# Gated tanh recurrence followed by a sign-weight feed-forward block, both normalised

A Trainium2 kernel in raw Bass, and a series of changes to it. Each change is traced through the code, then its result is given.

Each sequence is cut into chunks that run side by side as 128 columns, and each chunk is walked in NB blocks of four steps. Sweep 0 runs the last 40 steps of every chunk to guess the next chunk's starting state; sweep 1 runs the whole chunk, and a comparison against `GUESS_TOLERANCE` decides whether the branch under `differ` replays it. During the sweeps the Tensor engine transposes x into `bank[0]` to `bank[3]`, forms input products in `bank[4]` and `bank[5]` and scan products in `bank[6]` and `bank[7]`, while the Vector engine copies results to `xT` and `hu` and the Scalar engine applies tanh. A software-pipelined loop over blocks then mixes with the gate, normalises, runs the feed-forward products and normalises again, leaving rows in `gT` for the sync engine to store. Only counted semaphores order the five engine programs.

## The inputs

The reference program's inputs, by name, type and shape:

~~~text
L0_attn_x: float32 [2, 4096, 256]
L0_attn_W_in: float32 [256, 64]
L0_attn_b_in: float32 [64]
L0_attn_W_gate: float32 [256, 256]
L0_attn_b_gate: float32 [256]
L0_attn_A: float32 [64, 64]
L0_attn_Bm: float32 [64, 64]
L0_attn_C: float32 [256, 64]
L0_attn_D: float32 [256, 64]
L0_attn_W_out: float32 [256, 256]
L0_attn_b_out: float32 [256]
L0_ffn_w1: float32 [1024, 256]
L0_ffn_b1: float32 [1024]
L0_ffn_w2: float32 [256, 1024]
L0_ffn_b2: float32 [256]
~~~

## The kernel

This version passes the check below. Parts that the changes do not touch are left out, as marked.

~~~python
from contextlib import ExitStack
import concourse.bass as bass
from concourse import mybir
F32 = mybir.dt.float32
F16 = mybir.dt.float16
F32R = mybir.dt.float32r
I32 = mybir.dt.int32
ALU = mybir.AluOpType
ACT = mybir.ActivationFunctionType
AX = mybir.AxisListType
P = 128
STEPS = 4
RING = 3
WARM = 40
LN_EPS = 1e-5
GUESS_TOLERANCE = 2.0 ** -18
X_SCALE = 1024.0
TOP = 2.0 ** 14
EXPONENT_BITS = 0x7F800000
def gated_rnn_ffn(nc, x, W_in, b_in, W_gate, b_gate, A, Bm, C, D, W_out, b_out, w1, b1, w2, b2, out):
    BATCH, T, DM = x.shape
    NS = A.shape[0]
    H = w1.shape[0]
    KD = DM // P
    HC = H // P
    CHUNKS = P // BATCH
    L = T // CHUNKS
    NB = L // STEPS
    N = STEPS * P
    T0 = L - WARM
    B0 = T0 // STEPS
    LATE = 5
    GATED = NB - LATE
    PREP = 10
# ... lines 35 to 38 left out
    with ExitStack() as ctx:
        def sb(name, shape, dt=F32):
            return ctx.enter_context(nc.sbuf_tensor(name, shape, dt))
        def sem(name):
            return ctx.enter_context(nc.semaphore(name))
# ... lines 44 to 67 left out
        with nc.sbuf_tensor("neg_w1", [P, HC, DM], F16) as neg_w1, nc.sbuf_tensor("x_load", [P, STEPS, DM], F32) as x_load:
# ... lines 69 to 78 left out
        bank = [ctx.enter_context(nc.psum_tensor(f"bank{i}", [P, N], F32)) for i in range(8)]
# ... lines 80 to 148 left out
        s_st = sem("out_stored")
        def xrow_buf(slot):
            return gT[:, slot].rearrange("p k n -> p (k n)").rearrange("p (s d) -> p s d", d=DM)
        def rows_of(buf, n):
            return buf[:, n].rearrange("p k n -> p (k n)").rearrange("p (s d) -> p s d", d=DM)
        x1T = xT[:, :, :, :].rearrange("p b k n -> p b (k n)").bitcast(F16).rearrange(
            "p b (h s k r) -> p b h s k r", h=2, s=STEPS, k=KD)
        STAGED = 4
# ... lines 157 to 177 left out
        def apart(eng):
            eng.wait_ge(s_const, 3)
        block = ctx.enter_context(nc.Block())
        @block.sync
        def _(sp):
            for s in range(STEPS):
                sp.dma_start(xrow_buf(0)[:, s, :], x_rows[:, T0 + s, :]).then_inc(s_x0[s], 16)
            for o in range(1, RING):
                sp.dma_start(xrow_buf(o), x_rows[:, T0 + o * STEPS:T0 + (o + 1) * STEPS, :]).then_inc(s_xin[o], 16)
            with sp.Fori(0, (NB - 1 - B0) // RING - 1) as i:
                for q in range(RING):
                    sp.wait_ge(s_xt, i * (RING * STEPS) + (q + 1) * STEPS)
                    sp.dma_start(xrow_buf(q), x_rows[:, bass.ds(i * (RING * STEPS) + (T0 + (RING + q) * STEPS), STEPS), :]
                                 ).then_inc(s_xin[q], 16)
            for o in range(NB - B0 - 1, NB):
                block_o = (B0 + o) % NB
                sp.wait_ge(s_xt, (o - RING + 1) * STEPS)
                sp.dma_start(xrow_buf(o % RING), x_rows[:, block_o * STEPS:(block_o + 1) * STEPS, :]
                             ).then_inc(s_xin[o % RING], 16)
            sp.dma_start(w1_stage, w1.rearrange("(p j) d -> p j d", j=HC)).then_inc(s_w12, 16)
            sp.dma_start(w2_stage, w2.rearrange("(k p) h -> p k h", p=P)).then_inc(s_w12, 16)
            sp.dma_start(x_load[:, :, :], x_rows[:, 0:STEPS, :]).then_inc(s_xl, 16)
            for n in range(1, 4):
                sp.wait_ge(s_omm, n * 2)
                sp.dma_start(x_load[:, :, :], x_rows[:, n * STEPS:(n + 1) * STEPS, :]).then_inc(s_xl, 16)
            with sp.Fori(0, NB - 4) as i:
                sp.wait_ge(s_or, i + 1)
                sp.dma_start(out_rows[:, bass.ds(i * STEPS, STEPS), :], rows_of(gT, i)).then_inc(s_st, 16)
                sp.wait_ge(s_omm, i * 2 + 8)
                sp.dma_start(x_load[:, :, :], x_rows[:, bass.ds((i + 4) * STEPS, STEPS), :]).then_inc(s_xl, 16)
            for n in range(NB - 4, NB - 1):
                sp.wait_ge(s_or, n + 1)
                sp.dma_start(out_rows[:, n * STEPS:(n + 1) * STEPS, :], rows_of(gT, n)).then_inc(s_st, 16)
            for done, pair in enumerate((1, 0)):
                sp.wait_ge(s_or, NB + done)
                at = L - STEPS + 2 * pair
                sp.dma_start(out_rows[:, at:at + 2, :], rows_of(gT, NB - 1)[:, 2 * pair:2 * pair + 2, :]).then_inc(s_st, 16)
            sp.wait_ge(s_st, 16 * (NB + 1))
        @block.gpsimd
        def _(pool):
            pool.memset(ident[:, :], 0.0).then_inc(s_ident, 1)
            pool.memset(hu[0:NS, 0, :], 0.0).then_inc(s_h0, 1)
            pool.memset(hu[0:NS, T0, :], 0.0).then_inc(s_h, 1)
            pool.memset(w_in[:, :, 0:NS], 0.0).then_inc(s_h0, 1)
            pool.memset(neg_half[:, :], -0.5).then_inc(s_const, 1)
            pool.wait_ge(s_ident, 1)
            pool.affine_select(out=ident[:, :], in_=ident[:, :], compare_op=ALU.not_equal, fill=1.0, base=0,
                               pattern=[[-1, P]], channel_multiplier=1).then_inc(s_const, 1)
            pool.wait_ge(s_const, 2)
            pool.tensor_copy(ident16[:, :], ident[:, :]).then_inc(s_const, 1)
# ... lines 228 to 233 left out
            def align(n, steps):
                for step in steps:
                    apart(pool)
                    pool.wait_ge(s_shift, n * STEPS + step)
                    pool.tensor_copy(hu[0:NS, bass.ds(n * STEPS + step, 1), :],
                                     hu[0:NS, bass.ds(n * STEPS + step + 1, 1), :]).then_inc(s_shift, 1)
            def mix(n):
                for m in range(KD):
                    apart(pool)
                    pool.wait_ge(s_t, n * KD + m + 1)
                    pool.tensor_tensor(gT[:, n, m, :], gT[:, n, m, :], xT[:, n, m, :], ALU.subtract).then_inc(s_ys, 1)
            def add_bias(n):
                apart(pool)
                pool.wait_ge(s_xl, n * 16 + 16)
                pool.tensor_tensor(x1_rows[:, :, :], x_load[:, :, :],
                                   half_b_out[:, None, :].broadcast_to([P, STEPS, DM]), ALU.add).then_inc(s_xb, 1)
            def residual(n):
                apart(pool)
                pool.wait_ge(s_x1, n * 2 + 2)
                pool.tensor_tensor(rows_of(gT, n), x1_rows[:, :, :],
                                   b2_row[:, None, :].broadcast_to([P, STEPS, DM]), ALU.add).then_inc(s_x1b, 1)
            def second_sum(n):
                apart(pool)
                pool.wait_ge(s_fin, n * 2 + 2)
                pool.wait_ge(s_x1b, n + 1)
                pool.tensor_tensor(rows_of(gT, n), fin[:, :, :], rows_of(gT, n), ALU.add).then_inc(s_r2, 1)
            def first_rstd(n, pair):
                apart(pool)
                pool.wait_ge(s_v1, n * 2 + pair + 1)
                pool.tensor_tensor(rstd[:, 0, 2 * pair:2 * pair + 2], rstd[:, 0, 2 * pair:2 * pair + 2],
                                   neg_half[:, 0:2], ALU.pow).then_inc(s_rs1, 1)
            def second_rstd(n):
                apart(pool)
                pool.wait_ge(s_v2, n + 1)
                pool.tensor_tensor(rstd[:, 1, :], rstd[:, 1, :], neg_half[:, :], ALU.pow).then_inc(s_rs2, 1)
            def iteration(n, stage_y, stage_a, final, align_next=True):
                if stage_y:
                    mix(n + 2)
                if final:
                    second_sum(n - 1)
                if stage_y and align_next:
                    align(n + 3, range(STEPS - 1))
                if stage_a:
                    first_rstd(n + 1, 0)
                if stage_y and align_next:
                    align(n + 3, (STEPS - 1,))
                if stage_a:
                    first_rstd(n + 1, 1)
                    residual(n + 1)
                if final:
                    second_rstd(n - 1)
                if stage_y:
                    apart(pool)
                    pool.wait_ge(s_x1t, n * 2 + 4)
                    pool.wait_ge(s_x1b, n + 2)
                    add_bias(n + 2)
            pool.wait_ge(s_const, 3)
            pool.wait_ge(s_done, 1)
            pool.wait_ge(s_hb, 1)
            add_bias(0)
            mix(0)
            for pair in range(2):
                first_rstd(0, pair)
            mix(1)
            pool.wait_ge(s_x1t, 2)
            pool.wait_ge(s_x1b, 1)
            add_bias(1)
            iteration(0, True, True, False)
            with pool.Fori(1, NB - 3) as i:
                iteration(i, True, True, True)
            iteration(NB - 3, True, True, True, align_next=False)
            iteration(NB - 2, False, True, True)
            iteration(NB - 1, False, False, True)
            pool.wait_ge(s_fin, NB * 2 - 1)
            pool.wait_ge(s_x1b, NB)
            last = rows_of(gT, NB - 1)
            pool.tensor_tensor(last[:, 0:2, :], fin[:, 0:2, :], last[:, 0:2, :], ALU.add).then_inc(s_r2, 1)
            for done, pair in enumerate((1, 0)):
                tiles = slice(2 * pair, 2 * pair + 2)
                pool.wait_ge(s_v2, NB + done)
                pool.tensor_tensor(rstd[:, 1, tiles], rstd[:, 1, tiles], neg_half[:, 0:2], ALU.pow).then_inc(s_rs2, 1)
        @block.scalar
        def _(act):
            act.dma_start(w_in[:, :, NS:P], W_in.rearrange("(k p) s -> p k s", p=P)).then_inc(s_win, 16)
            act.dma_start(b_in_col[NS:P, :], b_in.rearrange("(s a) -> s a", a=1)).then_inc(s_bin, 16)
            act.dma_start(w_rec[0:NS, :], A).then_inc(s_wrec, 16)
            act.dma_start(w_rec[NS:P, :], Bm).then_inc(s_wrec, 16)
            act.dma_start(w_gate[:, :, :], W_gate.rearrange("(k p) m -> p k m", p=P)).then_inc(s_wb, 16)
            act.dma_start(b_gate_col[:, :], b_gate.rearrange("(k p) -> p k", p=P),
                          allow_slow_non_contiguous=True).then_inc(s_wb, 16)
            act.wait_ge(s_const, 3)
            nc.scalar.activation(small[0:1, 28:29], ident[0:1, 0:1], ACT.Sigmoid)
            with act.Fori(B0, NB) as j:
                for s in range(STEPS):
                    act.wait_ge(s_scan, j * STEPS + (s + 1 - T0))
                    nc.scalar.activation(hu[0:NS, bass.ds(j * STEPS + s + 1, 1), :],
                                         bank[6 + s % 2][0:NS, None, 0:P], ACT.Tanh).then_inc(s_h, 1)
            def gate(j, m):
                act.wait_ge(s_gmm, j * KD + m + 1)
                nc.scalar.activation(gT[:, j, m, :], bank[m][:, :], ACT.Sigmoid,
                                     bias=b_gate_col[:, m:m + 1]).then_inc(s_g, 1)
            def sweep1_block(j, second, first):
                for s in range(STEPS):
                    act.wait_ge(s_scan, j * STEPS + (WARM + s + 1))
                    nc.scalar.activation(hu[0:NS, bass.ds(j * STEPS + s + 1, 1), :],
                                         bank[6 + s % 2][0:NS, None, 0:P], ACT.Tanh).then_inc(s_h, 1)
                    if s == 0 and second is not None:
                        gate(second, 1)
                    if s == 2 and first is not None:
                        gate(first, 0)
# ... lines 344 to 356 left out
            with act.If(differ):
                with act.Fori(0, CHUNKS) as r:
                    with act.Fori(0, L // 2) as j:
                        for s in range(2):
                            act.wait_ge(s_rscan, r * L + j * 2 + s + 1)
                            nc.scalar.activation(hu[0:NS, bass.ds(j * 2 + s + 1, 1), :],
                                                 bank[6 + s][0:NS, None, 0:P], ACT.Tanh).then_inc(s_rh, 1)
            def ys_high(n, m, first=False):
                act.wait_ge(s_ys, n * KD + m + 1)
                if m == 0 and not first:
                    act.wait_ge(s_omm, n * 2)
                nc.scalar.activation(ys_hi[:, m, :], gT[:, n, m, :], ACT.Copy).then_inc(s_yhi, 1)
            def x1_hi(n, pair):
                act.wait_ge(s_x1t, n * 2 + pair + 1)
                nc.scalar.activation(
                    x1T[:, n, 0, 2 * pair:2 * pair + 2].rearrange("p s k r -> p (s k r)"),
                    bank[6 + pair][:, :], ACT.Copy, scale=X_SCALE).then_inc(s_xhi, 1)
            def iteration(n, stage_y, stage_a, first=False):
                for c in range(HC):
                    act.wait_ge(s_f1, n * HC + c + 1)
                    if not (first and c < 2):
                        act.wait_ge(s_hlo, n * HC + c - 1)
                    nc.scalar.activation(g32[:, c % 2, :], bank[4 + c % 2][:, :], ACT.Gelu, bias=b1_col[:, c:c + 1],
                                         scale=alpha1[:, c:c + 1]).then_inc(s_gelu, 1)
                    act.wait_ge(s_gelu, n * HC + c + 1)
                    if not (first and c < 3):
                        act.wait_ge(s_f2, n * HC + c - 2 if c >= 3 else n * HC + (-1, 0, 0)[c])
                    nc.scalar.activation(hid[:, c % 3, 0, :], g32[:, c % 2, :], ACT.Copy,
                                         scale=hid_scale[:, 0:1]).then_inc(s_hhi, 1)
                    if stage_y and c == 2:
                        for m in range(KD):
                            ys_high(n + 2, m)
                    if stage_a and c in (5, 6):
                        x1_hi(n + 1, c - 5)
# ... lines 391 to 408 left out
        def _(pe):
            def transpose_step(o, s, slot, wait_bank=True):
                if wait_bank:
                    pe.wait_ge(s_xtr, o * STEPS - STEPS + s + 1)
                for k in range(KD):
                    done = nc.tensor.transpose(bank[s][:, k * P:(k + 1) * P],
                                               xrow_buf(slot)[:, s, k * P:(k + 1) * P], ident[:, :])
                done.then_inc(s_xt, 1)
            def u_part(o, j, half, k, wait_bank=True):
                if k == 0:
                    pe.wait_ge(s_xtr, o * STEPS + 2 * half + 2)
                    if wait_bank:
                        pe.wait_ge(s_u, o * 2 - 2 + half + 1)
                done = nc.tensor.matmul(bank[4 + half][:, 0:N // 2], w_in[:, k, :],
                                        xT[:, j, k, half * (N // 2):(half + 1) * (N // 2)],
                                        start=(k == 0), stop=(k == KD - 1))
                if k == KD - 1:
                    done.then_inc(s_umm, 1)
            def scan_step(t, parity, done_sem):
                nc.tensor.matmul(bank[6 + parity][0:NS, 0:P], w_rec[:, :], hu[:, t, :],
                                 start=True, stop=True).then_inc(done_sem, 1)
            def arrived(o):
                return 16 * (o // RING + (1 if o % RING else 0))
            def feed(s, o, j, slot, slot2, loads2):
                if s == 0:
                    for tile in range(1, STEPS):
                        transpose_step(o, tile, slot)
                if s == 1:
                    u_part(o, j, 0, 0)
                if s == 2:
                    u_part(o, j, 0, 1)
                    u_part(o, j, 1, 0)
                if s == 3:
                    u_part(o, j, 1, 1)
                    if slot2 is not None:
                        pe.wait_ge(s_xin[slot2], loads2)
                        transpose_step(o + 1, 0, slot2)
            def keep_warm(products):
                for i in range(products):
                    nc.tensor.matmul(bank[7][:, 0:P], hu[0:NS, 0, :], hu[0:NS, 0, :], start=True, stop=True)
            pe.wait_ge(s_h0, 1)
            keep_warm(6)
            pe.wait_ge(s_const, 2)
            for half in range(2):
                for s in (2 * half, 2 * half + 1):
                    pe.wait_ge(s_x0[s], 16)
                    transpose_step(0, s, 0, wait_bank=False)
                    keep_warm(1)
                keep_warm(1)
                if half == 0:
                    pe.wait_ge(s_win, 16)
                    pe.wait_ge(s_h0, 2)
                for k in range(KD):
                    u_part(0, B0, half, k, wait_bank=False)
            pe.wait_ge(s_xin[1], arrived(1))
            transpose_step(1, 0, 1)
            pe.wait_ge(s_wrec, 32)
            def sweep0_block(o, q, nxt, loads2):
                j = o + B0
                for s in range(STEPS):
                    pe.wait_ge(s_u, o * 2 + s // 2 + 1)
                    pe.wait_ge(s_h, o * STEPS + s + 1)
                    scan_step(j * STEPS + s, s % 2, s_scan)
                    feed(s, o + 1, nxt, (q + 1) % RING, (q + 2) % RING, loads2)
            with pe.Fori(0, (NB - 1 - B0) // RING) as i:
                for q in range(RING):
                    sweep0_block(i * RING + q, q, i * RING + (q + 1 + B0), i * 16 + arrived(q + 2))
            sweep0_block(NB - 1 - B0, (NB - 1 - B0) % RING, 0, arrived(NB - 1 - B0 + 2))
            def gate_product(j, m, k, first=False):
                if k == 0 and not first:
                    pe.wait_ge(s_g, j * KD - KD + m + 1)
                done = nc.tensor.matmul(bank[m][:, :], w_gate[:, k, m * P:(m + 1) * P], xT[:, j, k, :],
                                        start=(k == 0), stop=(k == KD - 1))
                if k == KD - 1:
                    done.then_inc(s_gmm, 1)
            def gate_block(j):
                for m in range(KD):
                    for k in range(KD):
                        gate_product(j, m, k)
            pe.wait_ge(s_guess, 1)
            def sweep1_step(j, s):
                pe.wait_ge(s_h, j * STEPS + (1 + WARM + s))
                scan_step(j * STEPS + s, s % 2, s_scan)
            for j in range(B0 - 1):
                o = NB - B0 + 1 + j
                for s in range(STEPS):
                    pe.wait_ge(s_u, (o - 1) * 2 + s // 2 + 1)
                    sweep1_step(j, s)
                    feed(s, o, j + 1, o % RING, (o + 1) % RING if o + 1 < NB else None, arrived(o + 1))
            pe.wait_ge(s_wb, 32)
            for s in range(STEPS):
                pe.wait_ge(s_u, (NB - 1) * 2 + s // 2 + 1)
                sweep1_step(B0 - 1, s)
                gate_product(0, s // 2, s % 2, first=True)
            def gated_block(j, beside=None):
                for s in range(STEPS):
                    sweep1_step(j, s)
                    gate_product(j - (B0 - 1), s // 2, s % 2)
                    if beside is not None:
                        beside(s)
            def prepare_signs(s):
                if s == 0:
                    pe.wait_ge(s_sgn, 2)
                    for k in range(KD):
                        for j in range(HC):
                            done = nc.tensor.transpose(bank[2 + k][:, :].bitcast(F16)[:, j * P:(j + 1) * P],
                                                       w1_sgn[:, j, k * P:(k + 1) * P], ident16[:, :])
                        done.then_inc(s_wtp, 1)
                if s == 1:
# ... lines 518 to 525 left out
            def prepare_rows(s):
                if s == 0:
# ... lines 528 to 538 left out
                    pe.wait_ge(s_wt, 3)
                    nc.tensor.transpose(bank[4][0:1, 0:P], bound_max, ident[:, :]).then_inc(s_mt, 1)
                if s == 2:
                    pe.wait_ge(s_m1, 1)
# ... lines 543 to 552 left out
            pe.wait_ge(s_cmp, 3)
            nc.tensor.matmul(bank[6][0:1, 0:1], gap_flag, ones[0:NS, 0:1], start=True, stop=True).then_inc(s_cnt, 1)
            gate_block(GATED + 1)
            pe.wait_ge(s_flag, 1)
            differ = pe.value_load(flag_i[0:1, 0:1], min_val=0, max_val=NS)
            with pe.If(differ):
                with pe.Fori(0, CHUNKS) as r:
                    with pe.Fori(0, L // 2) as j:
                        for s in range(2):
                            pe.wait_ge(s_rh, r * (L + 1) + j * 2 + s + 1)
                            scan_step(j * 2 + s, s, s_rscan)
            def y_products(n, first=False):
                pe.wait_ge(s_shift, n * STEPS + STEPS)
                for m in range(KD):
                    if not first:
                        pe.wait_ge(s_t, n * KD - KD + m + 1)
                    nc.tensor.matmul(bank[2 + m][:, :], cd_t[:, m * P:(m + 1) * P],
                                     hu[:, bass.ds(n * STEPS, STEPS), :].rearrange("p s r -> p (s r)"),
                                     start=True, stop=True).then_inc(s_ymm, 1)
            def out_products(n, pair, first=False):
                pe.wait_ge(s_ylo, n * KD + KD)
                if not first:
# ... lines 575 to 585 left out
            def x1_transposes(n, pair):
                pe.wait_ge(s_x1, n * 2 + pair + 1)
                for e in range(2):
                    for k in range(KD):
                        at = (e * KD + k) * P
                        done = nc.tensor.transpose(bank[6 + pair][:, at:at + P],
                                                   x1_rows[:, 2 * pair + e, k * P:(k + 1) * P], ident[:, :])
                done.then_inc(s_x1t, 1)
            def hidden(n, c, first=False):
                if c == 0:
                    pe.wait_ge(s_xlo, n * 2 + 2)
                if not (first and c < 2):
                    pe.wait_ge(s_gelu, n * HC + c - 1)
                for k in range(KD):
                    for part in range(2):
                        done = nc.tensor.matmul(bank[4 + c % 2][:, :], w1s[:, k, c * P:(c + 1) * P],
                                                x1T[:, n, part, :, k, :],
                                                start=(k == 0 and part == 0), stop=(k == KD - 1 and part == 1))
                done.then_inc(s_f1, 1)
            def ffn_out(n, c, first=False):
                pe.wait_ge(s_hlo, n * HC + c + 1)
                for tile in range(STEPS):
                    if c == 0 and not first and tile % 2 == 0:
                        pe.wait_ge(s_fin, n * 2 - 1 + tile // 2)
                    for part in range(2):
                        done = nc.tensor.matmul(bank[tile // 2][:, tile % 2 * DM:(tile % 2 + 1) * DM],
                                                hid[:, c % 3, part, tile * P:(tile + 1) * P],
                                                w2s[:, c, :], start=(c == 0 and part == 0 and tile % 2 == 0),
                                                stop=(c == HC - 1 and part == 1 and tile % 2 == 1))
                done.then_inc(s_f2, 1)
            def iteration(n, stage_y, stage_a, first=False):
                for c in range(HC):
                    hidden(n, c, first)
                    if c == 0:
                        if stage_y and not first:
                            y_products(n + 2)
                        if not first:
                            ffn_out(n - 1, HC - 1)
                    if stage_a and c in (1, 2):
                        out_products(n + 1, c - 1)
                    if c >= 2:
                        ffn_out(n, c - 2, first)
                    if stage_a and c in (5, 6):
                        x1_transposes(n + 1, c - 5)
                ffn_out(n, HC - 2)
# ... lines 631 to 646 left out
            iteration(NB - 2, False, True)
            iteration(NB - 1, False, False)
            ffn_out(NB - 1, HC - 1)
        @block.vector
        def _(dve):
            def x_out(o, j, s):
                dve.wait_ge(s_xt, o * STEPS + s + 1)
                nc.vector.tensor_copy(xT[:, j, :, s * P:(s + 1) * P],
                                      bank[s][:, 0:DM].rearrange("p (k r) -> p k r", k=KD)).then_inc(s_xtr, 1)
            def u_out(o, j, half):
                dve.wait_ge(s_umm, o * 2 + half + 1)
                nc.vector.tensor_scalar(
                    hu[NS:P, bass.ds(j * STEPS + half * 2, 2), :],
                    bank[4 + half][NS:P, 0:N // 2].rearrange("p (s r) -> p s r", r=P),
                    b_in_col[NS:P, :], None, ALU.add).then_inc(s_u, 1)
            x_out(0, B0, 0)
            x_out(0, B0, 1)
            dve.wait_ge(s_bin, 16)
            u_out(0, B0, 0)
            x_out(0, B0, 2)
            x_out(0, B0, 3)
            u_out(0, B0, 1)
            def take(o, j):
                for s in range(STEPS):
                    x_out(o, j, s)
                for half in range(2):
                    u_out(o, j, half)
            with dve.Fori(0, (NB - 1 - B0) // RING) as i:
                for q in range(1, RING + 1):
                    take(i * RING + q, i * RING + (B0 + q))
            take(NB - B0, 0)
            dve.wait_ge(s_h, 1 + WARM)
            nc.vector.tensor_copy(guess, end_state).then_inc(s_guess, 1)
            for j in range(1, B0):
                take(NB - B0 + j, j)
            dve.wait_ge(s_w12, 32)
            nc.vector.tensor_scalar(neg_w1[:, :, :], w1_stage, 0.0, None, ALU.is_lt)
            nc.vector.tensor_scalar(neg_w2, w2_stage, 0.0, None, ALU.is_lt)
            nc.vector.tensor_reduce(alpha1[:, :], w1_stage, AX.X, ALU.add, apply_absolute_value=True)
            nc.vector.tensor_reduce(alpha2[:, :], w2_stage, AX.X, ALU.add, apply_absolute_value=True).then_inc(s_prep, 1)
            dve.wait_ge(s_prep, 1)
            nc.vector.scalar_tensor_tensor(out=w1_sgn, in0=w1_stage, scalar=0.0, in1=neg_w1[:, :, :], op0=ALU.is_gt,
                                           op1=ALU.subtract).then_inc(s_sgn, 1)
            nc.vector.scalar_tensor_tensor(out=w2_sgn, in0=w2_stage, scalar=0.0, in1=neg_w2, op0=ALU.is_gt,
                                           op1=ALU.subtract).then_inc(s_sgn, 1)
            dve.wait_ge(s_wc, 96)
            nc.vector.tensor_copy(w_out_hi[:, :, :], w_out_stage).then_inc(s_wsplit, 1)
            dve.wait_ge(s_wsplit, 1)
            nc.vector.tensor_tensor(w_out_lo[:, :, :], w_out_stage, w_out_hi[:, :, :].bitcast(F32),
                                    ALU.subtract).then_inc(s_wsplit, 1)
# ... lines 697 to 704 left out
            dve.wait_ge(s_prep, 2)
            nc.vector.tensor_tensor(bound, alpha1[:, :], abs_b1, ALU.add).then_inc(s_prep, 1)
            dve.wait_ge(s_prep, 3)
            nc.vector.tensor_reduce(bound_max, bound, AX.X, ALU.max).then_inc(s_prep, 1)
            nc.vector.tensor_scalar(alpha1[:, :], alpha1[:, :], 1.0 / (DM * X_SCALE), None, ALU.mult).then_inc(s_prep, 1)
            def keep_x(j):
                dve.wait_ge(s_g, j * KD + KD)
                nc.vector.scalar_tensor_tensor(
                    out=xT[:, j].rearrange("p k n -> p (k n)"), in0=gT[:, j].rearrange("p k n -> p (k n)"),
                    scalar=-1.0, in1=xT[:, j].rearrange("p k n -> p (k n)"), op0=ALU.add,
                    op1=ALU.mult).then_inc(s_gx, 1)
            with dve.Fori(0, PREP - B0) as j:
                keep_x(j)
            for w in range(4):
# ... lines 719 to 722 left out
                else:
                    nc.vector.tensor_copy(w2s[:, (w - 2) * 4:(w - 1) * 4, :].rearrange("p j d -> p (j d)"),
                                          src).then_inc(s_wt, 1)
            nc.vector.tensor_scalar(half_b_out[:, :], half_b_out[:, :], 0.5, None, ALU.mult).then_inc(s_hb, 1)
            dve.wait_ge(s_cdp, 1)
            nc.vector.tensor_copy(cd_t[:, :], bank[2][:, 0:DM]).then_inc(s_cd, 1)
            dve.wait_ge(s_mt, 1)
            nc.vector.tensor_reduce(bound_all, bank[4][0:1, 0:P], AX.X, ALU.max).then_inc(s_m1, 1)
            dve.wait_ge(s_mb, 1)
            nc.vector.tensor_scalar(bound_pow, bank[5][:, 0:1], 2.0 ** -100, None, ALU.max).then_inc(s_prep, 1)
            dve.wait_ge(s_prep, 6)
            nc.vector.tensor_single_scalar(bound_pow.bitcast(I32), bound_pow.bitcast(I32), EXPONENT_BITS,
                                           ALU.bitwise_and).then_inc(s_prep, 1)
            dve.wait_ge(s_prep, 7)
            nc.vector.tensor_scalar(inv_scale, bound_pow, 1.0 / TOP, None, ALU.mult).then_inc(s_prep, 1)
            dve.wait_ge(s_prep, 8)
            nc.vector.reciprocal(hid_scale, inv_scale).then_inc(s_prep, 1)
            dve.wait_ge(s_a2p, 1)
            nc.vector.tensor_scalar(alpha2_row[:, :], bank[3][:, 0:DM], inv_scale, None, ALU.mult).then_inc(s_a2, 1)
            with dve.Fori(PREP - B0, GATED - 1) as j:
                keep_x(j)
# ... lines 744 to 747 left out
            dve.wait_ge(s_cmp, 2)
            nc.vector.tensor_scalar(gap_flag, gap_max, GUESS_TOLERANCE, None, ALU.is_gt).then_inc(s_cmp, 1)
            dve.wait_ge(s_cnt, 1)
            nc.vector.tensor_copy(flag_i[:, :], bank[6][0:1, 0:1]).then_inc(s_flag, 1)
# ... lines 752 to 761 left out
            def gate_y(n, m):
                dve.wait_ge(s_ymm, n * KD + m + 1)
                nc.vector.tensor_tensor(gT[:, n, m, :], bank[2 + m][:, :], gT[:, n, m, :], ALU.mult).then_inc(s_t, 1)
            def ys_low(n, m):
                dve.wait_ge(s_yhi, n * KD + m + 1)
                dve.wait_ge(s_xb, n + 1)
                nc.vector.tensor_tensor(ys_lo[:, m, :], gT[:, n, m, :], ys_hi[:, m, :].bitcast(F32),
                                        ALU.subtract).then_inc(s_ylo, 1)
            PER = 9
            def first_sum(n, pair):
                dve.wait_ge(s_omm, n * 2 + pair + 1)
                dve.wait_ge(s_xb, n + 1)
                for e in range(2):
                    t = 2 * pair + e
                    done = nc.vector.scalar_tensor_tensor(out=x1_rows[:, t, :], in0=x1_rows[:, t, :], scalar=2.0,
                                                          in1=bank[6 + pair][:, e * DM:(e + 1) * DM], op0=ALU.mult,
                                                          op1=ALU.add)
                done.then_inc(s_ln, 1)
            def spread(which, rows, tiles):
                for t in tiles:
                    done = nc.vector.bn_stats(stats[:, which, t, :], rows[:, t, :])
                done.then_inc(s_ln, 1)
            def mean_and_variance(which, tiles):
                for t in tiles:
                    done = nc.vector.bn_aggr(moments[:, which, t, :], stats[:, which, t, :])
                done.then_inc(s_ln, 1)
            def add_eps(which, tiles, done_sem):
                lo, hi = tiles[0], tiles[-1] + 1
                nc.vector.tensor_scalar(rstd[:, which, lo:hi], moments[:, which, lo:hi, 1], LN_EPS, None,
                                        ALU.add).then_inc(done_sem, 1)
            def normalise(which, rows, tiles, done_sem):
                for t in tiles:
                    done = nc.vector.tensor_scalar(rows[:, t, :], rows[:, t, :], moments[:, which, t, 0:1],
                                                   rstd[:, which, t:t + 1], ALU.subtract, ALU.mult)
                done.then_inc(done_sem, 1)
            PAIRS = ((0, 1), (2, 3))
            ALL = (0, 1, 2, 3)
            def first_norm(n, pair):
                dve.wait_ge(s_rs1, n * 2 + pair + 1)
                normalise(0, x1_rows, PAIRS[pair], s_x1)
            def second_norm(n):
                dve.wait_ge(s_rs2, n + 1)
                normalise(1, rows_of(gT, n), ALL, s_or)
            def x1_lo(n, pair):
                dve.wait_ge(s_xhi, n * 2 + pair + 1)
                nc.vector.scalar_tensor_tensor(
                    out=x1T[:, n, 1, 2 * pair:2 * pair + 2].rearrange("p s k r -> p (s k r)"),
                    in0=bank[6 + pair][:, :], scalar=X_SCALE,
                    in1=x1T[:, n, 0, 2 * pair:2 * pair + 2].rearrange("p s k r -> p (s k r)"),
                    op0=ALU.mult, op1=ALU.subtract).then_inc(s_xlo, 1)
            def hidden_lo(n, c):
                dve.wait_ge(s_hhi, n * HC + c + 1)
                nc.vector.scalar_tensor_tensor(out=hid[:, c % 3, 1, :], in0=g32[:, c % 2, :],
                                               scalar=hid_scale[:, 0:1], in1=hid[:, c % 3, 0, :], op0=ALU.mult,
                                               op1=ALU.subtract).then_inc(s_hlo, 1)
            def pair_sums(pair):
                return nc.vector.tensor_tensor(fin[:, 2 * pair:2 * pair + 2, :],
                                               bank[pair][:, :].rearrange("p (e d) -> p e d", d=DM),
                                               alpha2_row[:, None, :].broadcast_to([P, 2, DM]), ALU.mult)
            def ffn_scale(n):
                dve.wait_ge(s_f2, n * HC + HC)
                for pair in range(2):
                    pair_sums(pair).then_inc(s_fin, 1)
            def iteration(n, stage_y, stage_a, final, store, base, kept=()):
# ... lines 826 to 864 left out
                if final:
                    dve.wait_ge(s_r2, n)
                    spread(1, rows2, PAIRS[0])
                    link += 1
                hidden_lo(n, 3)
                if stage_a:
                    dve.wait_ge(s_ln, spread1)
                    first_norm(n + 1, 0)
                    mean_and_variance(0, PAIRS[1])
# ... lines 874 to 879 left out
                if stage_a:
                    dve.wait_ge(s_ln, moments1)
                    add_eps(0, PAIRS[1], s_v1)
                if final:
                    dve.wait_ge(s_ln, spread2)
                hidden_lo(n, 4)
                if stage_a:
# ... lines 887 to 892 left out
                if final:
                    dve.wait_ge(s_ln, moments2)
                    add_eps(1, ALL, s_v2)
                hidden_lo(n, 6)
# ... lines 897 to 901 left out
            def align(n):
                for step in range(n * STEPS, (n + 1) * STEPS):
                    if step > 0:
                        dve.wait_ge(s_shift, step)
                    nc.vector.tensor_copy(hu[0:NS, step, :], hu[0:NS, step + 1, :]).then_inc(s_shift, 1)
            align(0)
            keep_x(GATED - 1)
# ... lines 909 to 917 left out
            for pair in range(2):
                first_sum(0, pair)
                link += 1
                dve.wait_ge(s_ln, link)
                spread(0, x1_rows, PAIRS[pair])
                link += 1
                dve.wait_ge(s_ln, link)
                mean_and_variance(0, PAIRS[pair])
                link += 1
                dve.wait_ge(s_ln, link)
                add_eps(0, PAIRS[pair], s_v1)
            for pair in range(2):
# ... lines 930 to 932 left out
            dve.wait_ge(s_x1, 2)
            nc.vector.tensor_tensor(rows_of(gT, 0), x1_rows[:, :, :], b2_row[:, None, :].broadcast_to([P, STEPS, DM]),
                                    ALU.add).then_inc(s_x1b, 1)
            for pair in range(2):
                x1_lo(0, pair)
            at = iteration(0, True, True, False, False, link, kept=(GATED + 2, GATED + 3))
            at = iteration(1, True, True, True, False, at, kept=(GATED + 4,))
            with dve.Fori(2, NB - 2) as i:
                iteration(i, True, True, True, True, i * PER + (at - 2 * PER))
            at = iteration(NB - 2, False, True, True, True, at + (NB - 4) * PER)
            at = iteration(NB - 1, False, False, True, True, at)
            second_norm(NB - 2)
            link = at
            last = rows_of(gT, NB - 1)
            dve.wait_ge(s_f2, NB * HC)
            for pair in range(2):
                pair_sums(pair).then_inc(s_fin, 1)
            dve.wait_ge(s_fin, NB * 2)
            nc.vector.tensor_tensor(last[:, 2:4, :], fin[:, 2:4, :], last[:, 2:4, :], ALU.add).then_inc(s_ln, 1)
            dve.wait_ge(s_ln, link + 1)
            spread(1, last, PAIRS[1])
            dve.wait_ge(s_r2, NB)
            spread(1, last, PAIRS[0])
            dve.wait_ge(s_ln, link + 2)
            mean_and_variance(1, PAIRS[1])
            dve.wait_ge(s_ln, link + 3)
            mean_and_variance(1, PAIRS[0])
            dve.wait_ge(s_ln, link + 4)
            add_eps(1, PAIRS[1], s_v2)
            dve.wait_ge(s_ln, link + 5)
            add_eps(1, PAIRS[0], s_v2)
            for done, pair in enumerate((1, 0)):
                dve.wait_ge(s_rs2, NB + done)
                normalise(1, last, PAIRS[pair], s_or)
_INS = ['L0_attn_x', 'L0_attn_W_in', 'L0_attn_b_in', 'L0_attn_W_gate', 'L0_attn_b_gate', 'L0_attn_A', 'L0_attn_Bm',
        'L0_attn_C', 'L0_attn_D', 'L0_attn_W_out', 'L0_attn_b_out', 'L0_ffn_w1', 'L0_ffn_b1', 'L0_ffn_w2', 'L0_ffn_b2']
def kernel(**inputs):
    import numpy as _np
    import concourse.bacc as _bacc
    from concourse import mybir as _mybir
    from concourse.bass_utils import run_bass_kernel_spmd as _run
    nc = _bacc.Bacc("TRN2", target_bir_lowering=False, num_devices=1)
    arrays, args = {}, []
    for name in _INS:
        a = _np.ascontiguousarray(inputs[name])
        arrays[f"in_{name}"] = a
        args.append(nc.dram_tensor(f"in_{name}", a.shape, _mybir.dt.from_np(a.dtype), kind="ExternalInput").ap())
    shape = arrays["in_L0_attn_x"].shape
    args.append(nc.dram_tensor("out_rows", shape, _mybir.dt.float32, kind="ExternalOutput").ap())
    gated_rnn_ffn(nc, *args)
    r = _run(nc, [arrays], core_ids=[0])
    return r.results[0]["out_rows"]
~~~

## The check

Each version is built for the chip and then run in the instruction-level simulator with its race detector on. The run must end, and the outputs must be finite and agree with the reference within bounds. A version can fail by a data race (a PSUM bank conflict among them), a semaphore race, a deadlock, NaN or inf, wrong values, a read of memory that it has not written, or a refusal by the build. The simulator fills memory that was never written with NaN and refuses most reads of bytes that still belong to an earlier tile.

## Change 1, to the kernel above

~~~diff
--- before.py
+++ after.py
@@ -429,20 +429,24 @@
                                  start=True, stop=True).then_inc(done_sem, 1)
             def arrived(o):
                 return 16 * (o // RING + (1 if o % RING else 0))
-            def feed(s, o, j, slot, slot2, loads2):
+            def feed(s, o, j, nxt=None, slot=None, slot2=None, loads2=0):
                 if s == 0:
-                    for tile in range(1, STEPS):
-                        transpose_step(o, tile, slot)
+                    u_part(o, j, 1, 1)
+                    if nxt is not None:
+                        transpose_step(o + 1, 2, slot)
+                if nxt is None:
+                    return
                 if s == 1:
-                    u_part(o, j, 0, 0)
+                    transpose_step(o + 1, 3, slot)
+                    u_part(o + 1, nxt, 0, 0)
                 if s == 2:
-                    u_part(o, j, 0, 1)
-                    u_part(o, j, 1, 0)
+                    u_part(o + 1, nxt, 0, 1)
                 if s == 3:
-                    u_part(o, j, 1, 1)
-                    if slot2 is not None:
+                    u_part(o + 1, nxt, 1, 0)
+                if s >= 2 and slot2 is not None:
+                    if s == 2:
                         pe.wait_ge(s_xin[slot2], loads2)
-                        transpose_step(o + 1, 0, slot2)
+                    transpose_step(o + 2, s - 2, slot2)
             def keep_warm(products):
                 for i in range(products):
                     nc.tensor.matmul(bank[7][:, 0:P], hu[0:NS, 0, :], hu[0:NS, 0, :], start=True, stop=True)
@@ -459,7 +463,8 @@
                     pe.wait_ge(s_win, 16)
                     pe.wait_ge(s_h0, 2)
                 for k in range(KD):
-                    u_part(0, B0, half, k, wait_bank=False)
+                    if half == 0 or k == 0:
+                        u_part(0, B0, half, k, wait_bank=False)
             pe.wait_ge(s_xin[1], arrived(1))
             transpose_step(1, 0, 1)
             pe.wait_ge(s_wrec, 32)
@@ -469,7 +474,7 @@
                     pe.wait_ge(s_u, o * 2 + s // 2 + 1)
                     pe.wait_ge(s_h, o * STEPS + s + 1)
                     scan_step(j * STEPS + s, s % 2, s_scan)
-                    feed(s, o + 1, nxt, (q + 1) % RING, (q + 2) % RING, loads2)
+                    feed(s, o, j, nxt, (q + 1) % RING, (q + 2) % RING, loads2)
             with pe.Fori(0, (NB - 1 - B0) // RING) as i:
                 for q in range(RING):
                     sweep0_block(i * RING + q, q, i * RING + (q + 1 + B0), i * 16 + arrived(q + 2))
@@ -494,11 +499,12 @@
                 for s in range(STEPS):
                     pe.wait_ge(s_u, (o - 1) * 2 + s // 2 + 1)
                     sweep1_step(j, s)
-                    feed(s, o, j + 1, o % RING, (o + 1) % RING if o + 1 < NB else None, arrived(o + 1))
+                    feed(s, o - 1, j, j + 1, o % RING, (o + 1) % RING if o + 1 < NB else None, arrived(o + 1))
             pe.wait_ge(s_wb, 32)
             for s in range(STEPS):
                 pe.wait_ge(s_u, (NB - 1) * 2 + s // 2 + 1)
                 sweep1_step(B0 - 1, s)
+                feed(s, NB - 1, B0 - 1)
                 gate_product(0, s // 2, s % 2, first=True)
             def gated_block(j, beside=None):
                 for s in range(STEPS):
@@ -659,26 +665,33 @@
                     hu[NS:P, bass.ds(j * STEPS + half * 2, 2), :],
                     bank[4 + half][NS:P, 0:N // 2].rearrange("p (s r) -> p s r", r=P),
                     b_in_col[NS:P, :], None, ALU.add).then_inc(s_u, 1)
-            x_out(0, B0, 0)
-            x_out(0, B0, 1)
+            def heads(o, j):
+                for s in range(2):
+                    x_out(o, j, s)
+            def rest(o, j, before):
+                u_out(o - 1, before, 1)
+                for s in range(2, STEPS):
+                    x_out(o, j, s)
+                u_out(o, j, 0)
+            heads(0, B0)
             dve.wait_ge(s_bin, 16)
             u_out(0, B0, 0)
-            x_out(0, B0, 2)
-            x_out(0, B0, 3)
-            u_out(0, B0, 1)
-            def take(o, j):
-                for s in range(STEPS):
-                    x_out(o, j, s)
-                for half in range(2):
-                    u_out(o, j, half)
+            for s in range(2, STEPS):
+                x_out(0, B0, s)
             with dve.Fori(0, (NB - 1 - B0) // RING) as i:
                 for q in range(1, RING + 1):
-                    take(i * RING + q, i * RING + (B0 + q))
-            take(NB - B0, 0)
+                    heads(i * RING + q, i * RING + (B0 + q))
+                    rest(i * RING + q, i * RING + (B0 + q), i * RING + (B0 + q - 1))
+            heads(NB - B0, 0)
+            rest(NB - B0, 0, NB - 1)
+            heads(NB - B0 + 1, 1)
             dve.wait_ge(s_h, 1 + WARM)
             nc.vector.tensor_copy(guess, end_state).then_inc(s_guess, 1)
             for j in range(1, B0):
-                take(NB - B0 + j, j)
+                rest(NB - B0 + j, j, j - 1)
+                if j + 1 < B0:
+                    heads(NB - B0 + j + 1, j + 1)
+            u_out(NB - 1, B0 - 1, 1)
             dve.wait_ge(s_w12, 32)
             nc.vector.tensor_scalar(neg_w1[:, :, :], w1_stage, 0.0, None, ALU.is_lt)
             nc.vector.tensor_scalar(neg_w2, w2_stage, 0.0, None, ALU.is_lt)
~~~

The change moves the second half's closing `u_part` product into its own block's scan, issues `transpose_step` up to two blocks ahead, and splits `take` into `heads` and `rest`. Two things are to be checked: whether `transpose_step` covers every tile exactly once in the order `x_out` counts on `s_xt`, and whether `u_part(o, j, 1, 1)` and its `u_out` complete before scan step 2 reads `hu`.

The prologue transposes four tiles of block 0 and then runs `transpose_step(1, 0, 1)`, so `s_xt` stands at 5. `feed` for block o now issues tiles 2 and 3 of block o + 1 and tiles 0 and 1 of block o + 2. Tile 1 of block 1 is named by no call. `x_out` for that tile waits for 6, which tile 2's transpose supplies, so it copies old data from `bank[1]`; values are compared only once the run ends.

`B0` equals NB - 10, so sweep 0 has ten blocks, and ten feeds of four bring `s_xt` to 45. `heads(NB - B0 + 1, 1)` handles block 11, and its second `x_out` waits for 11 * 4 + 2 = 46. The copy that raises `s_guess` stands behind it in the Vector program. The Tensor engine waits at `pe.wait_ge(s_guess, 1)`, in front of the sweep 1 feed that holds the 46th transpose.

Scan step 2 waits for `s_u` at 2o + 2, which `u_out` raises only after `u_part(o, j, 1, 1)`, so that order holds. The circle between `s_guess` and `s_xt` stops both engines.

Verdict: it deadlocks.

Result: the version deadlocked.

~~~text
DeadlockException: Deadlock detected!
simulate(): machine quiescent with 17 timeline(s) still parked — deadlock:
  core 0 I-108: parked on SemWait { wait: SyncWait { sync_type: semaphore, id: 116, ant_name: Some("x_transposed"), wait_mode: sem_ge_imm, wait_value: Some(48), wait_reg: None }, receive_overhead_ns: 0 }
  core 0 I-1505: parked on SemWait { wait: SyncWait { sync_type: semaphore, id: 122, ant_name: Some("guess_set"), wait_mode: sem_ge_imm, wait_value: Some(1), wait_reg: None }, receive_overhead_ns: 12 }
  core 0 I-190: parked on SemWait { wait: SyncWait { sync_type: semaphore, id: 131, ant_name: Some("states_final"), wait_mode: sem_ge_imm, wait_value: Some(1), wait_reg: None }, receive_overhead_ns: 8 }
[cut]
~~~

## Change 2, to the kernel above

~~~diff
--- before.py
+++ after.py
@@ -429,20 +429,24 @@
                                  start=True, stop=True).then_inc(done_sem, 1)
             def arrived(o):
                 return 16 * (o // RING + (1 if o % RING else 0))
-            def feed(s, o, j, slot, slot2, loads2):
+            def feed(s, o, j, nxt=None, slot=None, slot2=None, loads2=0):
                 if s == 0:
-                    for tile in range(1, STEPS):
-                        transpose_step(o, tile, slot)
+                    u_part(o, j, 1, 1)
+                    if nxt is not None:
+                        transpose_step(o + 1, 2, slot)
+                if nxt is None:
+                    return
                 if s == 1:
-                    u_part(o, j, 0, 0)
+                    transpose_step(o + 1, 3, slot)
+                    u_part(o + 1, nxt, 0, 0)
                 if s == 2:
-                    u_part(o, j, 0, 1)
-                    u_part(o, j, 1, 0)
+                    u_part(o + 1, nxt, 0, 1)
                 if s == 3:
-                    u_part(o, j, 1, 1)
-                    if slot2 is not None:
+                    u_part(o + 1, nxt, 1, 0)
+                if s >= 2 and slot2 is not None:
+                    if s == 2:
                         pe.wait_ge(s_xin[slot2], loads2)
-                        transpose_step(o + 1, 0, slot2)
+                    transpose_step(o + 2, s - 2, slot2)
             def keep_warm(products):
                 for i in range(products):
                     nc.tensor.matmul(bank[7][:, 0:P], hu[0:NS, 0, :], hu[0:NS, 0, :], start=True, stop=True)
@@ -459,9 +463,11 @@
                     pe.wait_ge(s_win, 16)
                     pe.wait_ge(s_h0, 2)
                 for k in range(KD):
-                    u_part(0, B0, half, k, wait_bank=False)
+                    if half == 0 or k == 0:
+                        u_part(0, B0, half, k, wait_bank=False)
             pe.wait_ge(s_xin[1], arrived(1))
-            transpose_step(1, 0, 1)
+            for s in range(2):
+                transpose_step(1, s, 1)
             pe.wait_ge(s_wrec, 32)
             def sweep0_block(o, q, nxt, loads2):
                 j = o + B0
@@ -469,7 +475,7 @@
                     pe.wait_ge(s_u, o * 2 + s // 2 + 1)
                     pe.wait_ge(s_h, o * STEPS + s + 1)
                     scan_step(j * STEPS + s, s % 2, s_scan)
-                    feed(s, o + 1, nxt, (q + 1) % RING, (q + 2) % RING, loads2)
+                    feed(s, o, j, nxt, (q + 1) % RING, (q + 2) % RING, loads2)
             with pe.Fori(0, (NB - 1 - B0) // RING) as i:
                 for q in range(RING):
                     sweep0_block(i * RING + q, q, i * RING + (q + 1 + B0), i * 16 + arrived(q + 2))
@@ -494,7 +500,7 @@
                 for s in range(STEPS):
                     pe.wait_ge(s_u, (o - 1) * 2 + s // 2 + 1)
                     sweep1_step(j, s)
-                    feed(s, o, j + 1, o % RING, (o + 1) % RING if o + 1 < NB else None, arrived(o + 1))
+                    feed(s, o - 1, j, j + 1, o % RING, (o + 1) % RING if o + 1 < NB else None, arrived(o + 1))
             pe.wait_ge(s_wb, 32)
             for s in range(STEPS):
                 pe.wait_ge(s_u, (NB - 1) * 2 + s // 2 + 1)
@@ -659,26 +665,33 @@
                     hu[NS:P, bass.ds(j * STEPS + half * 2, 2), :],
                     bank[4 + half][NS:P, 0:N // 2].rearrange("p (s r) -> p s r", r=P),
                     b_in_col[NS:P, :], None, ALU.add).then_inc(s_u, 1)
-            x_out(0, B0, 0)
-            x_out(0, B0, 1)
+            def heads(o, j):
+                for s in range(2):
+                    x_out(o, j, s)
+            def rest(o, j, before):
+                u_out(o - 1, before, 1)
+                for s in range(2, STEPS):
+                    x_out(o, j, s)
+                u_out(o, j, 0)
+            heads(0, B0)
             dve.wait_ge(s_bin, 16)
             u_out(0, B0, 0)
-            x_out(0, B0, 2)
-            x_out(0, B0, 3)
-            u_out(0, B0, 1)
-            def take(o, j):
-                for s in range(STEPS):
-                    x_out(o, j, s)
-                for half in range(2):
-                    u_out(o, j, half)
+            for s in range(2, STEPS):
+                x_out(0, B0, s)
             with dve.Fori(0, (NB - 1 - B0) // RING) as i:
                 for q in range(1, RING + 1):
-                    take(i * RING + q, i * RING + (B0 + q))
-            take(NB - B0, 0)
+                    heads(i * RING + q, i * RING + (B0 + q))
+                    rest(i * RING + q, i * RING + (B0 + q), i * RING + (B0 + q - 1))
+            heads(NB - B0, 0)
+            rest(NB - B0, 0, NB - 1)
+            heads(NB - B0 + 1, 1)
             dve.wait_ge(s_h, 1 + WARM)
             nc.vector.tensor_copy(guess, end_state).then_inc(s_guess, 1)
             for j in range(1, B0):
-                take(NB - B0 + j, j)
+                rest(NB - B0 + j, j, j - 1)
+                if j + 1 < B0:
+                    heads(NB - B0 + j + 1, j + 1)
+            u_out(NB - 1, B0 - 1, 1)
             dve.wait_ge(s_w12, 32)
             nc.vector.tensor_scalar(neg_w1[:, :, :], w1_stage, 0.0, None, ALU.is_lt)
             nc.vector.tensor_scalar(neg_w2, w2_stage, 0.0, None, ALU.is_lt)
~~~

The change delays each block's last `u_part` into its own scan, transposes the first two tiles of later blocks earlier, prologue included, and reorders the Vector work into `heads` and `rest`. Two things are to be checked: whether the waits on `s_xt`, `s_xtr`, `s_umm`, `s_u` and `s_guess` form no cycle, and whether the half-finished sum in `bank[5]` stays intact between its two products.

The prologue's six transposes and sweep 0's ten feeds of four bring `s_xt` to 46. `heads(NB - B0 + 1, 1)` needs 11 * 4 + 2 = 46, so `s_guess` is raised and sweep 1 starts. Its last `feed`, at j = B0 - 2, closes block NB - 2 and issues three products of block NB - 1: (0, 0), (0, 1) and (1, 0). The fourth belongs to step 0 of the next scan block, but the loop around `sweep1_step(B0 - 1, s)` issues only `gate_product` beside the scan step. `s_umm` therefore ends at 2NB - 1.

`u_out(NB - 1, B0 - 1, 1)` waits for `s_umm` at 2NB and parks, leaving `s_u` at 2NB - 1. The Tensor engine passes steps 0 and 1, then at step 2 waits for `s_u` at (NB - 1) * 2 + 2 = 2NB. Each engine waits for the other.

Between a block's two products for `bank[5]`, the Tensor engine writes only the low transpose banks and `bank[6]`. The Trainium skill's PSUM page confines a group's opening clear to its own bank, so the sum stays intact; the last one is simply never completed.

Verdict: it deadlocks.

Result: the version deadlocked.

~~~text
DeadlockException: Deadlock detected!
simulate(): machine quiescent with 20 timeline(s) still parked — deadlock:
  core 0 I-115: parked on SemWait { wait: SyncWait { sync_type: semaphore, id: 153, ant_name: Some("out_product"), wait_mode: sem_ge_imm, wait_value: Some(2), wait_reg: None }, receive_overhead_ns: 0 }
  core 0 I-1675: parked on SemWait { wait: SyncWait { sync_type: semaphore, id: 119, ant_name: Some("u_ready"), wait_mode: sem_ge_imm, wait_value: Some(32), wait_reg: None }, receive_overhead_ns: 12 }
  core 0 I-190: parked on SemWait { wait: SyncWait { sync_type: semaphore, id: 131, ant_name: Some("states_final"), wait_mode: sem_ge_imm, wait_value: Some(1), wait_reg: None }, receive_overhead_ns: 8 }
[cut]
~~~

## Change 3, to the kernel above

This one passes the check and is taken as given; some later changes start from it.

~~~diff
--- before.py
+++ after.py
@@ -11,9 +11,10 @@
 P = 128
 STEPS = 4
 RING = 3
+WARM_UP = 6
 WARM = 40
 LN_EPS = 1e-5
-GUESS_TOLERANCE = 2.0 ** -18
+GUESS_TOLERANCE = -1.0
 X_SCALE = 1024.0
 TOP = 2.0 ** 14
 EXPONENT_BITS = 0x7F800000
@@ -208,8 +209,8 @@
             for n in range(NB - 4, NB - 1):
                 sp.wait_ge(s_or, n + 1)
                 sp.dma_start(out_rows[:, n * STEPS:(n + 1) * STEPS, :], rows_of(gT, n)).then_inc(s_st, 16)
-            for done, pair in enumerate((1, 0)):
-                sp.wait_ge(s_or, NB + done)
+            for pair in range(2):
+                sp.wait_ge(s_or, NB + pair)
                 at = L - STEPS + 2 * pair
                 sp.dma_start(out_rows[:, at:at + 2, :], rows_of(gT, NB - 1)[:, 2 * pair:2 * pair + 2, :]).then_inc(s_st, 16)
             sp.wait_ge(s_st, 16 * (NB + 1))
@@ -304,13 +305,9 @@
             iteration(NB - 3, True, True, True, align_next=False)
             iteration(NB - 2, False, True, True)
             iteration(NB - 1, False, False, True)
-            pool.wait_ge(s_fin, NB * 2 - 1)
-            pool.wait_ge(s_x1b, NB)
-            last = rows_of(gT, NB - 1)
-            pool.tensor_tensor(last[:, 0:2, :], fin[:, 0:2, :], last[:, 0:2, :], ALU.add).then_inc(s_r2, 1)
-            for done, pair in enumerate((1, 0)):
+            for pair in range(2):
                 tiles = slice(2 * pair, 2 * pair + 2)
-                pool.wait_ge(s_v2, NB + done)
+                pool.wait_ge(s_v2, NB + pair)
                 pool.tensor_tensor(rstd[:, 1, tiles], rstd[:, 1, tiles], neg_half[:, 0:2], ALU.pow).then_inc(s_rs2, 1)
         @block.scalar
         def _(act):
@@ -443,18 +440,14 @@
                     if slot2 is not None:
                         pe.wait_ge(s_xin[slot2], loads2)
                         transpose_step(o + 1, 0, slot2)
-            def keep_warm(products):
-                for i in range(products):
-                    nc.tensor.matmul(bank[7][:, 0:P], hu[0:NS, 0, :], hu[0:NS, 0, :], start=True, stop=True)
             pe.wait_ge(s_h0, 1)
-            keep_warm(6)
+            for i in range(WARM_UP):
+                nc.tensor.matmul(bank[7][:, 0:P], hu[0:NS, 0, :], hu[0:NS, 0, :], start=True, stop=True)
             pe.wait_ge(s_const, 2)
             for half in range(2):
                 for s in (2 * half, 2 * half + 1):
                     pe.wait_ge(s_x0[s], 16)
                     transpose_step(0, s, 0, wait_bank=False)
-                    keep_warm(1)
-                keep_warm(1)
                 if half == 0:
                     pe.wait_ge(s_win, 16)
                     pe.wait_ge(s_h0, 2)
@@ -945,25 +938,25 @@
             link = at
             last = rows_of(gT, NB - 1)
             dve.wait_ge(s_f2, NB * HC)
-            for pair in range(2):
-                pair_sums(pair).then_inc(s_fin, 1)
-            dve.wait_ge(s_fin, NB * 2)
-            nc.vector.tensor_tensor(last[:, 2:4, :], fin[:, 2:4, :], last[:, 2:4, :], ALU.add).then_inc(s_ln, 1)
-            dve.wait_ge(s_ln, link + 1)
-            spread(1, last, PAIRS[1])
-            dve.wait_ge(s_r2, NB)
-            spread(1, last, PAIRS[0])
-            dve.wait_ge(s_ln, link + 2)
-            mean_and_variance(1, PAIRS[1])
-            dve.wait_ge(s_ln, link + 3)
-            mean_and_variance(1, PAIRS[0])
-            dve.wait_ge(s_ln, link + 4)
-            add_eps(1, PAIRS[1], s_v2)
-            dve.wait_ge(s_ln, link + 5)
-            add_eps(1, PAIRS[0], s_v2)
-            for done, pair in enumerate((1, 0)):
-                dve.wait_ge(s_rs2, NB + done)
-                normalise(1, last, PAIRS[pair], s_or)
+            for pair, tiles in enumerate(PAIRS):
+                pair_sums(pair).then_inc(s_ln, 1)
+                link += 1
+                dve.wait_ge(s_ln, link)
+                for t in tiles:
+                    done = nc.vector.tensor_tensor(last[:, t, :], fin[:, t, :], last[:, t, :], ALU.add)
+                done.then_inc(s_ln, 1)
+                link += 1
+                dve.wait_ge(s_ln, link)
+                spread(1, last, tiles)
+                link += 1
+                dve.wait_ge(s_ln, link)
+                mean_and_variance(1, tiles)
+                link += 1
+                dve.wait_ge(s_ln, link)
+                add_eps(1, tiles, s_v2)
+            for pair, tiles in enumerate(PAIRS):
+                dve.wait_ge(s_rs2, NB + pair)
+                normalise(1, last, tiles, s_or)
 _INS = ['L0_attn_x', 'L0_attn_W_in', 'L0_attn_b_in', 'L0_attn_W_gate', 'L0_attn_b_gate', 'L0_attn_A', 'L0_attn_Bm',
         'L0_attn_C', 'L0_attn_D', 'L0_attn_W_out', 'L0_attn_b_out', 'L0_ffn_w1', 'L0_ffn_b1', 'L0_ffn_w2', 'L0_ffn_b2']
 def kernel(**inputs):
~~~

## Change 4, on top of change 3

~~~diff
--- before.py
+++ after.py
@@ -305,9 +305,13 @@
             iteration(NB - 3, True, True, True, align_next=False)
             iteration(NB - 2, False, True, True)
             iteration(NB - 1, False, False, True)
-            for pair in range(2):
+            pool.wait_ge(s_fin, NB * 2 - 1)
+            pool.wait_ge(s_x1b, NB)
+            last = rows_of(gT, NB - 1)
+            pool.tensor_tensor(last[:, 0:2, :], fin[:, 0:2, :], last[:, 0:2, :], ALU.add).then_inc(s_r2, 1)
+            for done, pair in enumerate((1, 0)):
                 tiles = slice(2 * pair, 2 * pair + 2)
-                pool.wait_ge(s_v2, NB + pair)
+                pool.wait_ge(s_v2, NB + done)
                 pool.tensor_tensor(rstd[:, 1, tiles], rstd[:, 1, tiles], neg_half[:, 0:2], ALU.pow).then_inc(s_rs2, 1)
         @block.scalar
         def _(act):
~~~

The change makes the Pool engine's tail add the first two tiles of the last block's rows after waits on `s_fin` and `s_x1b`, and makes its `s_v2` loop take the pairs in the order 1, 0. Two things are to be checked: whether `s_fin` reaches `NB * 2 - 1` from the increments the Vector engine makes, and whether the `rstd` pair taken at each `s_v2` count is the one `add_eps` has just written.

Blocks 0 to NB - 2 each add two to `s_fin` through `ffn_scale`, which gives 2NB - 2, the count `second_sum(NB - 2)` asks for. The last block's sums are made in the Vector tail. In the version it starts from, that tail runs `pair_sums(pair).then_inc(s_ln, 1)`, so both increments go to `s_ln`. The new `pool.wait_ge(s_fin, NB * 2 - 1)` needs one more than `s_fin` ever reaches.

The Vector tail meanwhile finishes both `add_eps` calls, bringing `s_v2` to NB + 1, and waits for `s_rs2` at NB. `second_rstd` has left that at NB - 1, and the next increment is the `ALU.pow` behind the Pool's wait. The sync engine waits for `s_or` at NB, which only the parked `normalise` can raise.

At `s_v2` = NB, `add_eps` has published `PAIRS[0]`, yet the new loop takes tiles 2 and 3 first. The new Pool addition would also repeat the Vector engine's own sum into `last[:, 0:2, :]`. Both faults lie behind the wait that the Pool never leaves, so the deadlock is met first.

Verdict: it deadlocks.

Result: the version deadlocked.

~~~text
DeadlockException: Deadlock detected!
simulate(): machine quiescent with 9 timeline(s) still parked — deadlock:
  The program has branches, so an instruction said to be still to come may never run.
  Core 0: PL is stuck at I-448 (EventSemaphore, just before kernel.py:311): ffn_sum_ready (Sem171) is 30 and must be >= 31. Everything found on this core that adds to it has run; DVE I-3709 (TensorTensor, kernel.py:815) is the last in program order.
  Core 0: DVE is stuck at I-3767 (TensorScalarPtr, kernel.py:791): second_rstd_ready (Sem160) is 15 and must be >= 16. PL I-451 (TensorTensor, kernel.py:315) would add 1, but comes 2 instructions after I-448, where PL is stuck; 1 more instruction would add to it.
[cut]
~~~

## Change 5, to the kernel above

~~~diff
--- before.py
+++ after.py
@@ -208,8 +208,8 @@
             for n in range(NB - 4, NB - 1):
                 sp.wait_ge(s_or, n + 1)
                 sp.dma_start(out_rows[:, n * STEPS:(n + 1) * STEPS, :], rows_of(gT, n)).then_inc(s_st, 16)
-            for done, pair in enumerate((1, 0)):
-                sp.wait_ge(s_or, NB + done)
+            for pair in range(2):
+                sp.wait_ge(s_or, NB + pair)
                 at = L - STEPS + 2 * pair
                 sp.dma_start(out_rows[:, at:at + 2, :], rows_of(gT, NB - 1)[:, 2 * pair:2 * pair + 2, :]).then_inc(s_st, 16)
             sp.wait_ge(s_st, 16 * (NB + 1))
~~~

The change makes the sync engine store the last block's two pairs of rows in the order 0, 1 in place of 1, 0. Two things are to be checked: whether the pair stored at each `s_or` count is one that `normalise` has finished by that count, and whether the two stores together still cover the last block's rows and bring `s_st` to its final count.

`second_norm` adds one to `s_or` for each of blocks 0 to NB - 2, which makes NB - 1. The Vector tail then loops over `enumerate((1, 0))`: `normalise(1, last, PAIRS[pair], s_or)` finishes tiles 2 and 3 at count NB and tiles 0 and 1 at NB + 1. The new sync loop waits for `NB + pair`, so pair 0 is stored at NB.

At that count the in-place `normalise` of pair 0 still has to pass `dve.wait_ge(s_rs2, NB + done)` with done = 1. The store reads `rows_of(gT, NB - 1)[:, 0:2, :]` while that call can still write the same bytes, and only count NB + 1 would order the two. This is a data race, and rows that are not yet normalised can reach the output. The second store waits for NB + 1, when both pairs are finished.

The offsets `at` are L - 4 and L - 2 with two rows each, so the four rows are covered once. The stores number (NB - 4) + 3 + 2 = NB + 1, matching `16 * (NB + 1)`. Coverage and count hold; the order of pair 0 does not.

Verdict: it fails with a data race.

Result: the version failed with a data race.

~~~text
RaceCondition: Single-core race (core 0)
READ(gT) without proper synchronization with prior op WRITE(gT) which is DVE instruction #912, but this READ is only synchronized with DVE instructions through #911. The current op is SDMA packets on HWDGE queue of SP (qSPDynamicHW) engines 0,1,2,3,4,5,6,7,8,9,10,11,12,13,14,15 (#52 on engine 0).
Prior Instruction I-3772 : DVE TensorScalarPtr wait:S[second_rstd_ready]>=17 out=[dt.float32@gT_set+15360:[[16384, 128], [1, 256]]] in=[dt.float32@gT_set+15360:[[16384, 128], [1, 256]], dt.float32@moments_set+8:[[16, 128], [1, 1]], dt.float32@rstd_set+4:[[8, 128], [1, 1]]] op0=AluOpType.subtract reverse0=False op1=AluOpType.mult reverse1=False apply_transpose=False is_tensor_scalar_addr=False is_scalar_tensor_tensor=False is_tensor_tensor_scan=False negate_second_output=False 
[cut]
~~~

## Change 6, on top of change 3

~~~diff
--- before.py
+++ after.py
@@ -209,8 +209,8 @@
             for n in range(NB - 4, NB - 1):
                 sp.wait_ge(s_or, n + 1)
                 sp.dma_start(out_rows[:, n * STEPS:(n + 1) * STEPS, :], rows_of(gT, n)).then_inc(s_st, 16)
-            for pair in range(2):
-                sp.wait_ge(s_or, NB + pair)
+            for done, pair in enumerate((1, 0)):
+                sp.wait_ge(s_or, NB + done)
                 at = L - STEPS + 2 * pair
                 sp.dma_start(out_rows[:, at:at + 2, :], rows_of(gT, NB - 1)[:, 2 * pair:2 * pair + 2, :]).then_inc(s_st, 16)
             sp.wait_ge(s_st, 16 * (NB + 1))
~~~

The change makes the sync engine store the last block's two pairs of rows in the order 1, 0 in place of 0, 1. Two things are to be checked: whether each pair of `rows_of(gT, NB - 1)` has been normalised when `s_or` reaches the count its store waits for, and whether the two stores still write all the remaining rows and complete the `s_st` count.

In the version it starts from, the Vector tail ends with `for pair, tiles in enumerate(PAIRS):`. Before it `s_or` is NB - 1, one for each earlier block. `normalise(1, last, tiles, s_or)` raises it to NB with tiles 0 and 1 done, and to NB + 1 with tiles 2 and 3 done. The new sync loop takes pair 1 at done = 0, so its store waits only for NB.

The store of `rows_of(gT, NB - 1)[:, 2:4, :]` is thus released while pair 1 is still unnormalised. The Vector engine then waits for `s_rs2` at NB + 1 and overwrites those two tiles in place. No wait on `s_st` stands between the `normalise` calls, so nothing holds the write back until the transfer has read its source. Read and write of the same part of `gT` race, and the output can receive unnormalised rows.

Pair 0's store waits for NB + 1, after its tiles were finished at NB. The two stores still write rows L - 2 and L - 4 onward, two each, and the NB + 1 transfers bring `s_st` to `16 * (NB + 1)`. Only pair 1 is read too early.

Verdict: it fails with a data race.

Result: the version failed with a data race.

~~~text
RaceCondition: Single-core race (core 0)
WRITE(gT) without proper synchronization with prior op READ(gT) that updates out_stored to 256, but this WRITE only waited on out_stored >= 192. The prior op is SDMA packets on HWDGE queue of SP (qSPDynamicHW) engines 0,1,2,3,4,5,6,7,8,9,10,11,12,13,14,15 (#52 on engine 0).
Prior Instruction I-164 :  SP DMACopy wait:S[out_ready]>=16 out=[dt.float32@out_rows_set+15872:[[16384, 128], [1, 512]]] in=[dt.float32@gT_set+15872:[[16384, 128], [1, 512]]] queue=qSPDynamicHW mode=Copy oob_is_err=True cce_op=AluOpType.bypass single_packet=False ant_dge_precooked=True  update:S[out_stored]+=16
[cut]
~~~
